# A change to a kernel

A Trainium2 kernel in raw Bass. Each change is traced through the code before it is run; then its result is given, and at the end why.

## The inputs

From the reference program:

~~~python
kernel_name = 'mk_adj_preln_d4_adj_r2_0abb9e'
~~~

The reference program's inputs, by name, type and shape:

~~~text
x: float32 [2048, 128]
adj: float32 [2048, 2048]
L0_gnn_W: float32 [128, 128]
L0_gnn_b: float32 [128]
L1_gnn_W1: float32 [64, 128]
L1_gnn_W2: float32 [64, 64]
L1_gnn_W3: float32 [64, 128]
L1_gnn_U1: float32 [2, 128, 128]
L1_gnn_U2: float32 [2, 128, 128]
L1_gnn_ln_g: float32 [128]
L1_gnn_ln_b: float32 [128]
L2_gnn_W: float32 [128, 128]
L3_gnn_weight: float32 [128, 128]
L3_gnn_bias: float32 [128]
~~~

## The kernel

This version passes the check below. Parts that the changes do not touch are left out, as marked.

~~~python
from contextlib import ExitStack, contextmanager
import numpy as np
import concourse.bass as bass
from concourse import mybir
ALU = mybir.AluOpType
ACT = mybir.ActivationFunctionType
AX = mybir.AxisListType
F32 = mybir.dt.float32
I32 = mybir.dt.int32
U8 = mybir.dt.uint8
P = 128
N = 2048
NT = N // P
DA = 64
BK = 512
G = BK // P
NB = NT // G
STEPS = 2
TOP_P = 0.9
LN_EPS = 1e-5
CLIP0 = 0.02
Z90 = 1.2816
D90 = 0.1755
BEND = 8.0
REACH = 1.2
REACH_HI = 1.95
SOFT = (40.0, 20.0)
AHEAD = 7.0
ROUNDING = 2e-5
LEAN = 0.2
UNIT = 2 * P
UNITS = N // UNIT
UNITS_IN = (6, 2, 0, 0, 6, 2, 0, 0)
HALF = NT // 2
ABOVE = 1.0001
TOP = 8
TIE = 8
UNSURE = 4
WINDOW = 32
SETS = 8
MAXNORM = float(np.float32(1.0 - 1e-5))
# ... lines 42 to 48 stand in the diff
        self.eng, self.sem, self.base, self.n = eng, sem, 0, 0
    def put(self, ins):
        ins.then_inc(self.sem, 1)
        self.n += 1
    def wait(self, back=0):
        self.eng.wait_ge(self.sem, self.base + self.n - back)
    def __call__(self, ins):
        self.put(ins)
        self.wait()
    def settle(self):
        self.eng.sem_inc(self.sem, 1)
        self.n += 1
    @contextmanager
    def loop(self, i, trips, each):
        at = self.base + self.n
        self.base, self.n = at + i * each, 0
        yield
        assert self.n == each, (self.n, each)
        self.base, self.n = at + trips * each, 0
def over(ap, shape):
    return ap.unsqueeze(2).to_broadcast(shape)
def gnn_kernel(nc, x, adj, W0, b0, W1, W2, W3, U1, U2, ln_g, ln_b, L2W, L3W, b3, out):
    x_rows = x.rearrange("(t p) c -> p t c", p=P)
    out_rows = out.rearrange("(t p) c -> p t c", p=P)
    adj_tiles = adj.rearrange("(t p) j -> p t j", p=P)
    keep_x1 = nc.dram_tensor("keep_x1", [N, P], F32).ap().rearrange("(t p) c -> p t c", p=P)
    keep_at = nc.dram_tensor("keep_at", [UNITS * P, NT * UNIT], F32).ap()\
        .rearrange("(u p) (j c) -> p u j c", p=P, c=UNIT)
    deg_dram = nc.dram_tensor("keep_degrees", [NT, P], F32).ap()
    with ExitStack() as ctx:
        def sb(name, shape, dt=F32):
            return ctx.enter_context(nc.sbuf_tensor(name, shape, dt))
# ... lines 81 to 89 left out
        XT = sb("XT", [P, N])
        XR = XT[:, :].rearrange("p (t c) -> p t c", c=P)
        keys = K[:, :, :].rearrange("p t c -> p (t c)")
        ST = [sb(f"ST{i}", [P, BK]) for i in range(2)]
        T = sb("T", [P, G, P])
        WT = sb("WT", [P, 9, P])
        BC = sb("BC", [P, 4, P])
        ident = sb("ident", [P, P])
        W0s = XT[:, 0:P]
        cands = [row[:, r, :] for r in (4, 5, 12, 13)]
        tied = row[:, 10, :]
        act_junk = [row[:, 8, 3 * BK:4 * BK].bitcast(U8), BC[:, :, :].rearrange("p m c -> p (m c)").bitcast(U8)]
        slab = AT[:, UNITS - 1, :, :]
        Xf = row[:, 11, :].rearrange("p (t c) -> p t c", c=P)
        unit_st = [row[:, 8, 2 * BK + q * UNIT:2 * BK + (q + 1) * UNIT] for q in range(2)]
        tops = [row[:, 9, (m + 1) * BK:(m + 1) * BK + SETS * G * TOP].rearrange("p (k e) -> p k e", k=G)
                for m in range(2)]
        lists = row[:, 9, 3 * BK:4 * BK]
        L, LS = [lists[:, m * G * WINDOW:(m + 1) * G * WINDOW].rearrange("p (k e) -> p k e", k=G) for m in range(2)]
        CUT, MK = [row[:, 9, m * BK + BK // 2:m * BK + BK // 2 + G * (WINDOW - 1)].rearrange("p (k e) -> p k e", k=G)
                   for m in (1, 2)]
        V, CU = [lists[:, BK // 2 + m * G * TOP:BK // 2 + (m + 1) * G * TOP].rearrange("p (k e) -> p k e", k=G)
                 for m in range(2)]
        junks = [row[:, 10, k * BK:(k + 1) * BK].bitcast(U8) for k in range(G)]
        xa_rows = row[:, 6, :].rearrange("p (t c) -> p t c", c=P)
        xaT = row[:, 7, :]
        stg = [row[:, 8, i * BK:(i + 1) * BK] for i in range(2)]
        xa2T = row[:, 9, 0:BK]
        M = EA[:, 2, :].rearrange("p (t c) -> p t c", c=P)
        xs = EA[:, 1, 0:BK]
        hs = EA[:, 1, BK:2 * BK]
# ... lines 121 to 139 left out
        soft, num, den, pa, pb, ahead, seen8, after, f_old = [se[:, m, :] for m in range(9)]
        odd_group = row[:, 9, 2 * BK - 9 * G:2 * BK].rearrange("p (m k) -> p m k", k=G)
        guesses = [se[:, 9:18, :], odd_group]
        Lw = sb("Lw", [P, G])
        below = sb("below", [P, 2, G])
        is_neg = sb("is_neg", [P, G], I32)
        sZ = sb("sZ", [P, 2, G])
        br = sb("br", [P, 8, G])
        new = sb("new", [P, 6, G])
        whalf = sb("whalf", [P, 2, G])
        Fv = sb("Fv", [P, G])
        up = sb("up", [P, G], I32)
        dn = sb("dn", [P, G], I32)
        uf = sb("uf", [P, G])
        ne = sb("ne", [P, G])
        bi = sb("bi", [P, 1], I32)
        s4 = sb("s4", [P, 6, G])
        clip = sb("clip", [P, 3])
        fl = sb("fl", [P, 32], I32)
        ft = sb("ft", [P, 32], I32)
        ones = sb("ones", [P, WINDOW])
        Sk = sb("Sk", [P, G])
        rS = sb("rS", [P, 2, G])
        h3_rows = [T, U[:, 3 * G:4 * G, :]]
        kept_pos = [U[:, G * (q + 1):G * (q + 2), :] for q in range(2)]
        hy = EA[:, 1, 2 * BK:2 * BK + 12 * NT].rearrange("p (m t) -> p m t", t=NT)
        sqj = EA[:, 3, 0:BK].rearrange("p (k c) -> p k c", c=P)
        hm = EA[:, 1, 2 * BK + 12 * NT:2 * BK + 13 * NT].bitcast(I32)
        PS = ctx.enter_context(nc.psum_tensor("PS", [P, 8, BK], F32))
        def bank(b):
            return PS[:, b, :]
        def halves(b):
# ... lines 172 to 190 stand in the diff
         ksum_ok, mean_mm, mean_ok, lnz_ok, gap_ok, guess_steps, guess_ok,
         cs_ok, at_saved, un_half, un_st, un_t, un_row, un_pr, un_z, th_ok, sum_ok, roots_ok, fin_sq, bias_ok, h2_t, h2_st, hw_mm, x2_ok, mask_ok,
         ln_steps, ln_sq, ln_var, ln_pow, ln_root, ln_y, ln_t, ln_ts, ln_x, ln_x2, h2_act, diag_ok, early_in, x2_dma) = [sem(n) for n in names.split()]
        slab_in = [sem(f"slab_in{i}") for i in range(2)]
        nat_in = [sem(f"nat_in{i}") for i in range(G)]
        nat_eb = [sem(f"nat_eb{i}") for i in range(G)]
        nat_ring = [sem(f"nat_ring{i}") for i in range(3)]
        x1_dma = [sem(f"x1_dma{i}") for i in range(NB)]
        at_back = [sem(f"at_back{i}") for i in range(NB)]
        out_done = [sem(f"out_done{i}") for i in range(2)]
        one_from = {"pe": (s_mm, h_t, ps_t, xc_mm, mx_mm, h3_t),
                    "act": (h_st, s_out, ps_st, mx_sb), "dve": (ps_row,)}
        def start_at_one(eng, name):
            for s in one_from[name]:
                eng.sem_inc(s, 1)
        BOTH = (0, NB)
        MEANS = P
        LN_ROOTS = 3 * NB + 8
        AHEAD_BLOCKS = NB - 1
        RING = G * AHEAD_BLOCKS
        LN_ORDER = ((0, 0), (0, 1), (1, 0), (1, 1), (2, 0), (2, 1))
        ORDER = (2, 3, 1, 0)
        FRONT = (NT // 2, NT)
        REAR = (0, NT // 2)
        FINAL = (4, 5, 0, 3)
        ring = [row[:, r, :] for r in (14, 15, 11)]
        IN_EA = range(2 * G - 1, RING - 1)
        def natural(t):
            if t in IN_EA:
                return EA[:, t - IN_EA[0], :]
            return ring[t % 3] if t < RING else EB[:, t % G, :]
# ... lines 222 to 236 left out
        def row_sum_done(t):
            by_act = sum(summed_by_act(s) for s in range(t + 1))
            return (nat_act, by_act) if summed_by_act(t) else (nat_sum, t + 1 - by_act)
        def half(gi, k):
            return 4 * (k % 2) if gi in BOTH else 0
        def sums_by(gi, m=0):
# ... lines 243 to 245 left out
        def thresholds_by(gi, m=0):
# ... lines 247 to 249 left out
        raw = hr
        small = [(W0s, W0), (BC[:, B0, :], b0.unsqueeze(0).to_broadcast([P, P])), (raw[0:DA, 0, :], W1),
                 (raw[0:DA, 1, :], W3), (raw[0:DA, 2, 0:DA], W2), (raw[:, 3, :], U1[0]), (raw[:, 4, :], U1[1]),
                 (raw[:, 5, :], U2[0]), (raw[:, 6, :], U2[1]), (raw[:, 7, :], L2W), (raw[:, 8, :], L3W)]
# ... lines 254 to 256 left out
        def _(sp):
            for s in range(G):
                sp.dma_start(EA[:, s, :], adj_tiles[:, s, :]).then_inc(nat_in[s], 16)
                if s == 0:
                    sp.dma_start(K[:, :, :], x_rows).then_inc(in_x, 16)
            for t in range(G, NT):
                done, count = row_sum_done(t - G)
                sp.wait_ge(at_t, 4 * (t - G + 1))
# ... lines 265 to 267 left out
            sp.dma_start(deg_dram, ST[1][0:NT, 0:P]).then_inc(deg_d1, 16)
            sp.wait_ge(deg_d1, 16)
            sp.wait_ge(at_t, 4 * NT)
            sp.dma_start(EA[:, 3, :], deg_dram.rearrange("t p -> (t p)").unsqueeze(0).to_broadcast([P, N]))\
              .then_inc(deg_d2, 16)
            sp.wait_ge(at_out, 4 * NT + 4)
            with sp.Fori(0, UNITS) as u:
                sp.dma_start(keep_at[:, bass.ds(u, 1), :, :], AT[:, bass.ds(u, 1), :, :]).then_inc(at_saved, 16)
            for b in range(NB):
                sp.wait_ge(x1_ok, b + 1)
# ... lines 278 to 305 left out
            sp.wait_ge(exp_ok, 2 * NT)
            sp.dma_start(K[:, :, :], keep_x1).then_inc(late_in, 16)
# ... lines 308 to 314 left out
            for n, src in ((1, ln_g), (2, ln_b), (3, b3)):
                sp.dma_start(BC[:, n, :], src.unsqueeze(0).to_broadcast([P, P])).then_inc(bc_dma, 16)
# ... lines 317 to 339 left out
        def _(pool):
            pool.memset(ident[:, :], 0.0).then_inc(pool_steps, 1)
            pool.wait_ge(pool_steps, 1)
            pool.affine_select(out=ident[:, :], in_=ident[:, :], compare_op=ALU.not_equal, fill=1.0, base=0,
                               pattern=[[-1, P]], channel_multiplier=1).then_inc(ident_ok, 1)
            pool.memset(ex[:, 0, :], -0.5).then_inc(expo_ok, 1)
            pool.memset(ex[:, 1, :], 0.5).then_inc(expo_ok, 1)
            pool.wait_ge(ident_ok, 1)
            pool.wait_ge(expo_ok, 2)
            def power(dst, src, e, n, count):
                pool.wait_ge(pw_in, count)
                pool.tensor_tensor(dst, src, ex[:, e, 0:n], ALU.pow).then_inc(pw_out, 1)
# ... lines 352 to 372 left out
            for gi in range(STEPS * NB):
                if gi == STEPS * NB - 1:
                    pool.wait_ge(un_z, 2 * UNITS)
                    pool.wait_ge(early_in, 3 * 16)
                    pool.tensor_tensor(WT[:, U1T, :], ident[:, :], early_g, ALU.mult).then_inc(diag_ok, 1)
                    pool.wait_ge(diag_ok, 1)
                    norm_root(0)
                pool.wait_ge(exp_ok, G * gi + G)
# ... lines 381 to 409 left out
            pool.wait_ge(pw_out, n + 1)
# ... lines 411 to 416 left out
                power(sm[:, 2:4, :].rearrange("p a b -> p (a b)"), sm[:, 0:2, :].rearrange("p a b -> p (a b)"),
                      1, 2 * G, n + 1 + b)
        @block.tensor
        def _(pe):
            def turn(dst, src):
                p = src.shape[0]
                return pe.transpose(dst, src, ident[0:p, 0:p])
            start_at_one(pe, "pe")
            pe.wait_ge(ident_ok, 1)
            with pe.Fori(0, NB) as i:
                for s in range(G):
                    t = i * G + s
                    pe.wait_ge(nat_in[s], 16 * (i + 1))
                    for b in range(4):
                        pe.wait_ge(at_out, 4 * t + b + 1)
                        for k in range(4):
                            j = 4 * b + k
                            tr = turn(bank(4 + b)[:, k * P:(k + 1) * P], EA[:, s, j * P:(j + 1) * P])
                        tr.then_inc(at_t, 1)
                    if s == 2:
                        pe.wait_ge(h_ready, i + 1)
                        pe.wait_ge(h_st, 1 + i)
                        for k in range(4):
                            tr = turn(bank(0)[:, k * P:(k + 1) * P], T[:, k, :])
                        tr.then_inc(h_t, 1)
                    if s == 3:
                        pe.wait_ge(h_st, 1 + i + 1)
                        pe.wait_ge(s_out, 1 + i)
                        pe.wait_ge(in_small, 16 * len(small))
                        for k in range(4):
                            mm = pe.matmul(bank(1)[:, k * P:(k + 1) * P], ST[0][:, k * P:(k + 1) * P], W0s,
# ... lines 448 to 453 stand in the diff
            for k in range(4):
                turn(bank(5)[:, k * P:(k + 1) * P], raw[:, 4 + k, :])
            turn(bank(6)[:, 0:P], raw[:, 8, :]).then_inc(wt_t, 1)
            pe.wait_ge(nd_ok, 1)
            turn(bank(2)[0:NT, 0:P], nd[:, :]).then_inc(deg_t, 1)
            def first_rows(b):
                q = b % 2
                pe.wait_ge(ps_st, 1 + b + 1)
                if b > 0:
                    pe.wait_ge(ps_row, 1 + b)
                for k in range(4):
                    tr = turn(bank(6)[:, k * P:(k + 1) * P], ST[q][:, k * P:(k + 1) * P])
                tr.then_inc(ps_t, 1)
            def unit_sums(u):
                p, c = u // UNITS, u % UNITS
                if u == UNITS:
                    pe.wait_ge(un_row, UNITS)
                if u > 0:
                    pe.wait_ge(un_st, u)
                    pe.wait_ge(un_row, min(u, UNITS))
                left = hr if p == 0 else Xf
                for j in range(NT):
                    if j % HALF == 0:
                        pe.wait_ge(slab_in[j // HALF], 16 * (u + 1))
                    mm = pe.matmul(bank(6)[:, 2 * P:4 * P], left[:, j, :], slab[:, j, :],
                                   start=(j == 0), stop=(j == NT - 1))
                    if j == HALF - 1:
                        mm.then_inc(un_half, 1)
                    if j == 0:
                        for k in range(2):
                            pe.matmul(bank(6)[:, (2 + k) * P:(3 + k) * P], left[:, 2 * c + k, :], ident[:, :],
                                      start=False, stop=False)
                mm.then_inc(un_half, 1)
            def unit_rows(u):
                p, c = u // UNITS, u % UNITS
                st = unit_st[u % 2]
                pe.wait_ge(un_st, u + 1)
                if p == 0:
                    for k in range(2):
                        tr = turn(bank(6)[:, (2 + k) * P:(3 + k) * P], st[:, k * P:(k + 1) * P])
                    tr.then_inc(un_t, 1)
                if u > 0:
                    pe.wait_ge(un_z, u)
                for k in range(2):
                    mm = pe.matmul(bank(7)[:, (2 + k) * P:(3 + k) * P], st[:, k * P:(k + 1) * P], WT[:, U1T + p, :],
# ... lines 499 to 505 stand in the diff
                    pe.wait_ge(h_st, 1 + NB)
                    pe.wait_ge(s_out, 1 + NB)
                    pe.wait_ge(deg_s, 1)
                for k in range(4):
                    tr = turn(bank(b)[:, k * P:(k + 1) * P], hr[:, 4 * b + k, :])
# ... lines 511 to 522 stand in the diff
                for j in range(NT):
                    if b == 0 and j % G == 0:
                        pe.wait_ge(y_ok, j // G + 1)
                    mm = pe.matmul(halves(4 + b % 2), R[:, j, :], AT[:, 2 * b:2 * b + 2, j, :],
                                   start=(j == 0), stop=(j == NT - 1))
                    if 0 < b < NB - 1 and j == 3:
                        first_rows(b - 1)
                    if b == NB - 1 and j in MEANWHILE:
                        MEANWHILE[j]()
# ... lines 532 to 538 stand in the diff
            def queries(step, g):
                src = XT if step == 0 else xaT
                gi = NB * step + g
                if gi - 1 in BOTH:
                    pe.wait_ge(exp_ok, G * gi)
                if gi > 0:
                    pe.wait_ge(q_out, gi)
                if gi > 2:
                    pe.wait_ge(z_ok, G * (gi - 1 if gi == NB + 1 else gi - 2))
                issued = units_by(NB * step + (1 if g == 3 else 0))
                if g == 2:
# ... lines 550 to 556 stand in the diff
                pe.wait_ge(ksum_ok, step + 1)
                if gi > 0:
                    pe.wait_ge(mean_ok, gi)
                for k in range(G):
                    mm = pe.matmul(bank(6)[:, MEANS + G * (gi % 2) + k:MEANS + G * (gi % 2) + k + 1],
                                   ST[1][:, k * P:(k + 1) * P], ksum[:, :], start=True, stop=True)
                mm.then_inc(mean_mm, 1)
            def logit_part(to, k, n):
                half_rows = slice(0, DA) if n % 2 == 0 else slice(DA, P)
                return pe.matmul(bank(to + n), ST[1][half_rows, k * P:(k + 1) * P],
                                 keys[half_rows, n * BK:(n + 1) * BK], start=True, stop=True)
            def logits(step, g, k):
                gi = NB * step + g
                pe.wait_ge(q_out, gi + 1)
                if gi in BOTH:
                    used = G * gi + k - 1 if k > 1 else G * gi
                else:
                    used = G * gi + k
                if used > 0:
                    pe.wait_ge(exp_ok, used)
                if gi in BOTH and k == 1:
                    pe.wait_ge(mean_ok, gi + 1)
                for n in range(4):
                    mm = logit_part(half(gi, k), k, n)
                mm.then_inc(logits_ok, 1)
            def unit(step, g, u, early=False):
                pe.wait_ge(mean_ok, NB * step + (2 if early else min(g + 3, NB)))
                if step + g > 0:
                    pe.wait_ge(z_ok, G * (NB * step + g))
                unit_sums(u)
                unit_rows(u)
            def result_turned(step, g, k):
# ... lines 589 to 593 left out
                pe.wait_ge(q_out, min(gi + 3, NB + 1 if step == 0 else 2 * NB))
                src = xa_rows[:, G * g + k, :] if step == 0 else T[:, k, :]
                turn(bank(7)[:, 0:P], src).then_inc(ex_turned, 1)
            def projected(step, g, k):
                pe.wait_ge(exT_ok, G * (NB * step + g) + k + 1)
                aT = xaT[:, (G * g + k) * P:(G * g + k + 1) * P] if step == 0 else xa2T[:, k * P:(k + 1) * P]
                pe.matmul(bank(7)[:, P:2 * P], aT, WT[:, U2T + step, :], start=True, stop=False)
# ... lines 601 to 604 left out
            def attend(step, g, k, between=None, normed=None):
# ... lines 606 to 616 left out
                def turns(b):
# ... lines 618 to 622 left out
                    for n in range(4):
                        j = 4 * b + n
                        tr = turn(bank(4 + b % 2)[:, n * P:(n + 1) * P], cands[k][:, j * P:(j + 1) * P])
# ... lines 626 to 660 left out
            def rows_turned(b, h):
# ... lines 662 to 665 left out
                    pe.wait_ge(ln_x2, G)
                if b < 2:
                    pe.wait_ge(z_ok, NT + G * (b + 1) + h)
                for k in range(2):
                    tr = turn(turned_at(b, h)[:, k * P:(k + 1) * P], R[:, G * b + 2 * h + k, :])
                tr.then_inc(ln_t, 1)
            def rows_summed(b, h):
                pe.wait_ge(ln_ts, 2 * b + h + 1)
                if b == 0:
                    pe.wait_ge(early_in, 3 * 16)
                    pe.wait_ge(diag_ok, 1)
                elif b == 1:
                    pe.wait_ge(late_in, 16)
                else:
                    pe.wait_ge(z_ok, NT + RING)
                own = x1_first[:, 2 * h:2 * h + 2, :] if b == 0 else K[:, G * b + 2 * h:G * b + 2 * h + 2, :]
                for k in range(2):
                    to = summed_at(b, h)[:, k * P:(k + 1) * P]
                    pe.matmul(to, ST[0][:, (2 * h + k) * P:(2 * h + k + 1) * P], WT[:, U1T, :], start=True, stop=False)
                    pe.matmul(to, ident[:, :], own[:, k, :], start=False, stop=False)
                    mm = pe.matmul(to, ident[:, :], early_b, start=False, stop=True)
                mm.then_inc(ln_x, 1)
            def multiplied(t):
                here, count = natural_in(t)
                pe.wait_ge(here, count)
                if t < RING:
                    pe.wait_ge(h2_act, G * (t // G + 1))
                else:
                    pe.wait_ge(h2_ok, 1 + (t - RING) // 2)
                for n in range(4):
                    mm = pe.matmul(bank(n), hr[:, t, :], natural(t)[:, n * BK:(n + 1) * BK],
                                   start=(t == 0), stop=(t == NT - 1))
# ... lines 698 to 704 stand in the diff
                    for n in range(3):
                        pe.wait_ge(k_out, n + 1)
                        logit_part(0, 0, n)
                        if n < 2:
                            logit_part(4, 1, n)
                    hr_turned(3)
                    keys_of(3)
                    pe.wait_ge(k_out, 4)
                    logit_part(0, 0, 3).then_inc(logits_ok, 1)
                    means(0, 0)
                    logit_part(4, 1, 3)
                    pe.wait_ge(mean_ok, 1)
                    logit_part(4, 1, 2).then_inc(logits_ok, 1)
                    for k in range(2, G):
                        logits(0, 0, k)
                else:
                    later_keys(3)
                    pe.wait_ge(k_out, NB + 4)
                    logit_part(0, 0, 3).then_inc(logits_ok, 1)
                    means(1, 0)
                    for n in (0, 1, 3):
                        logit_part(4, 1, n)
                    pe.wait_ge(mean_ok, NB + 1)
                    logit_part(4, 1, 2).then_inc(logits_ok, 1)
                    for k in range(2, G):
                        logits(1, 0, k)
                queries(step, 1)
                means(step, 1)
                logits(step, 1, 0)
                for g in range(NB):
                    more = g < NB - 1
                    if step == 0 and not more:
                        pe.wait_ge(exp_ok, NT)
# ... lines 738 to 756 left out
                    if gi == 2 * NB - 2:
                        pe.wait_ge(exp_ok, 2 * NT)
                        for t in range(3):
                            multiplied(t)
                if step == 0:
                    later_keys(2)
                    pe.wait_ge(q_out, NB + 1)
                    for n in range(3):
                        pe.wait_ge(k_out, NB + n + 1)
# ... lines 766 to 780 left out
            def h2_turned(b):
                for k in range(4):
                    tr = turn(bank(4 + b)[:, k * P:(k + 1) * P], hr[:, b * G + k, :])
# ... lines 784 to 794 left out
            for n in range(NB):
                pe.wait_ge(m_st, n + 1)
                pe.wait_ge(h2_st, n + 1)
                for k in range(4):
                    mm = pe.matmul(bank(4 + n)[:, k * P:(k + 1) * P], ST[n % 2][:, k * P:(k + 1) * P],
                                   WT[:, L2WT, :], start=True, stop=True)
                mm.then_inc(m_t, 1)
            def own_part(b):
                for k in range(4):
                    mm = pe.matmul(bank(b)[:, k * P:(k + 1) * P], XT[:, (b * G + k) * P:(b * G + k + 1) * P],
                                   WT[:, L2WT, :], start=True, stop=True)
                mm.then_inc(hw_mm, 1)
            def combined(i, part):
                q = i % 2
                if part == 0:
                    pe.wait_ge(ps_st, 1 + NB + i + 1)
                    pe.wait_ge(ps_row, 1 + NB + i)
                    for k in range(4):
                        tr = turn(bank(6)[:, k * P:(k + 1) * P], ST[q][:, k * P:(k + 1) * P])
                    tr.then_inc(ps_t, 1)
                elif part == 1:
                    pe.wait_ge(h3_ok, i + 1)
                    pe.wait_ge(x2_ok, NB)
                    for k in range(4):
                        tr = turn(bank(1)[:, k * P:(k + 1) * P], h3_rows[q][:, k, :])
                    tr.then_inc(h3_t, 1)
                else:
                    pe.wait_ge(h3_st, 1 + i)
                    pe.wait_ge(mx_sb, 1 + i)
                    for k in range(4):
                        mm = pe.matmul(bank(2)[:, k * P:(k + 1) * P], hs[:, k * P:(k + 1) * P], WT[:, L3WT, :],
# ... lines 826 to 844 left out
            def last_rows(b):
# ... lines 846 to 850 left out
                for k in range(4):
                    tr = turn(bank(6 + q)[:, k * P:(k + 1) * P], ST[q][:, k * P:(k + 1) * P])
# ... lines 853 to 870 left out
        @block.scalar
        def _(act):
            def settle():
                act.sem_inc(act_steps, 1)
            def copy(dst, src):
                return act.activation(dst, src, ACT.Copy)
            start_at_one(act, "act")
            act.preload_act_table_set("natural_log_exp_and_others")
            for dst, src in small:
                act.dma_start(dst, src).then_inc(in_small, 16)
            act.sem_inc(at_out, 4)
            row_junk = ST[1][:, :].bitcast(U8)
            for i in range(NB):
                for s in range(G):
                    t = i * G + s
                    if summed_by_act(t):
                        done, count = row_sum_done(t)
                        act.wait_ge(nat_in[s], 16 * (i + 1))
                        if count > 1:
                            act.wait_ge(done, count - 1)
                        act.activation(row_junk, EA[:, s, :], ACT.Copy, accum_out=nd[:, t:t + 1]).then_inc(done, 1)
                    for b in range(4):
                        act.wait_ge(at_t, 4 * t + b + 1)
                        settle()
                        copy(AT[:, bass.ds(2 * i + s // 2, 1), 4 * b:4 * b + 4, s % 2 * P:s % 2 * P + P]
                             .rearrange("p u j c -> p (u j) c"), rows(4 + b)).then_inc(at_out, 1)
                    if s == 2:
                        act.wait_ge(h_t, 1 + i + 1)
                        act.wait_ge(s_mm, 1 + i)
                        copy(ST[0][:, :], bank(0)).then_inc(h_st, 1)
                    if s == 3:
                        act.wait_ge(s_mm, 1 + i + 1)
# ... lines 903 to 919 stand in the diff
                        act.wait_ge(sums, j - 1)
                    act.activation(EA[:, j % 2, :].rearrange("p (u c) -> p u c", c=UNIT), AT[:, :, j, :], ACT.Copy,
                                   accum_out=cs[:, j:j + 1]).then_inc(sums, 1)
            def first_out(b):
                act.wait_ge(ps_mm, b + 1)
                act.wait_ge(ps_t, 1 + b - 1)
                copy(ST[b % 2][:, :], bank(4 + b % 2)).then_inc(ps_st, 1)
            def hr_turned(b):
                act.wait_ge(h_t, 1 + NB + b + 1)
                copy(XT[:, b * BK:(b + 1) * BK], bank(b)).then_inc(h_st, 1)
            def keys_of(step, n):
                act.wait_ge(k_mm, 4 * step + n + 1)
                act.activation(keys[:, n * BK:(n + 1) * BK], bank(n), ACT.Copy,
                               accum_out=ksum4[:, n:n + 1]).then_inc(k_out, 1)
            act.wait_ge(deg_d1, 16)
            SUMS_BY = (0, 6, 11, 16)
            for b in range(NB - 1):
                column_sums(SUMS_BY[b], SUMS_BY[b + 1])
                first_out(b)
            hr_turned(0)
            hr_turned(1)
# ... lines 941 to 946 stand in the diff
            copy(ST[1][:, :], bank(7)).then_inc(q_out, 1)
            for n in range(2, NB):
                if n == 3:
                    hr_turned(3)
                act.wait_ge(x1_dma[n], 16)
                keys_of(0, n)
# ... lines 953 to 958 stand in the diff
                act.wait_ge(un_half, 2 * u + 2)
                if u > 1:
                    act.wait_ge(un_pr, u - 1)
                copy(unit_st[u % 2], bank(6)[:, 2 * P:4 * P]).then_inc(un_st, 1)
            def unit_rows(u):
                p, c = u // UNITS, u % UNITS
                if p == 0:
                    act.wait_ge(un_t, u + 1)
                    for k in range(2):
                        j = 2 * c + k
                        o = act.activation(Xf[:, j, :], bank(6)[:, (2 + k) * P:(3 + k) * P], ACT.Copy,
                                           scale=ri[:, j:j + 1])
                    o.then_inc(un_row, 1)
                act.wait_ge(un_pr, u + 1)
                for k in range(2):
                    j = 2 * c + k
                    o = act.activation((R if p == 0 else XR)[:, j, :], bank(7)[:, (2 + k) * P:(3 + k) * P], ACT.Copy,
                                       scale=ri[:, j:j + 1])
                o.then_inc(un_z, 1)
            def unit(u):
                unit_sums(u)
                unit_rows(u)
            def exponential(step, g, k):
                gi = NB * step + g
                E = EA if g % 2 == 0 else EB
                if k == 0 and gi > 1:
                    act.wait_ge(root_ok, gi - 1)
                    act.wait_ge(kept_ok, gi - 1)
                if k == 0 and gi == 1:
                    act.wait_ge(at_saved, 16 * UNITS)
                act.wait_ge(negmax_ok, G * gi + k + 1)
                b = half(gi, k)
                act.activation(E[:, k, :], PS[:, b:b + 4, :].rearrange("p a b -> p (a b)"), ACT.Exp,
                               bias=negmax[:, g % 2, k:k + 1],
                               accum_out=Z[:, g % 2, k:k + 1]).then_inc(exp_ok, 1)
                if k == G - 1:
                    act.wait_ge(exp_ok, G * gi + G)
# ... lines 996 to 1019 left out
            def attend(step, g, k, between=None, normed=None, inside=None):
                gi = NB * step + g
                def result_out(k):
                    c = G * gi + k
                    act.wait_ge(ex_turned, c + 1)
                    dst = xaT[:, (G * g + k) * P:(G * g + k + 1) * P] if step == 0 else xa2T[:, k * P:(k + 1) * P]
                    copy(dst, bank(7)[:, 0:P]).then_inc(exT_ok, 1)
# ... lines 1027 to 1030 left out
                    if step == 0:
                        copy(R[:, t, :], bank(7)[:, P:2 * P]).then_inc(z_ok, 1)
# ... lines 1033 to 1038 left out
                for b in range(4):
# ... lines 1040 to 1043 left out
                    copy(stg[b % 2], bank(4 + b % 2)).then_inc(e_copied, 1)
# ... lines 1045 to 1058 left out
            def squared_rows(b, src):
                bt = slice(b * G, (b + 1) * G)
                w(act.activation(Dn[:, bt], rs[:, bt], ACT.Copy, scale=-1.0 / P))
                for k in range(G):
                    t = b * G + k
                    act.activation(hr[:, t, :], src[:, k, :], ACT.Square, bias=Dn[:, t:t + 1],
# ... lines 1065 to 1083 left out
            def turned_out(b, h):
# ... lines 1085 to 1087 left out
                copy(ST[0][:, 2 * h * P:2 * (h + 1) * P], turned_at(b, h)).then_inc(ln_ts, 1)
# ... lines 1089 to 1104 left out
            for step in range(STEPS):
                if step == 1:
                    keys_of(1, 3)
# ... lines 1108 to 1113 left out
                for g in range(NB):
# ... lines 1115 to 1125 left out
                    elif step == 0:
                        keys_of(1, 0)
                        keys_of(1, 1)
# ... lines 1129 to 1164 left out
                if step == 0:
                    keys_of(1, 2)
# ... lines 1167 to 1179 left out
            for b in range(NB):
                act.wait_ge(h2_t, b + 1)
                copy(XT[:, b * BK:(b + 1) * BK], bank(4 + b)).then_inc(h2_st, 1)
            for n in range(NB):
# ... lines 1184 to 1186 left out
                copy(ST[n % 2][:, :], bank(n)).then_inc(m_st, 1)
            def function(dst, src, f, n, **k):
                act.wait_ge(af_in, n)
                act.activation(dst, src, f, **k).then_inc(af_out, 1)
# ... lines 1191 to 1198 left out
            for i in range(NB + 1):
                if i == NB - 1:
                    logs(FRONT, 1)
                if i > 0:
# ... lines 1203 to 1206 left out
                    copy(hs, bank(1)).then_inc(h3_st, 1)
# ... lines 1208 to 1213 left out
                if i < NB:
                    act.wait_ge(ps_mm, NB + i + 1)
                    act.wait_ge(ps_t, 1 + NB + i - 1)
                    copy(ST[i % 2][:, :], bank(4 + i % 2)).then_inc(ps_st, 1)
                if i > 0:
# ... lines 1219 to 1223 left out
                    copy(M[:, b * G:(b + 1) * G, :], rows(2)).then_inc(mx_sb, 1)
# ... lines 1225 to 1229 left out
            for b in range(NB):
# ... lines 1231 to 1233 left out
                copy(ST[q][:, :], bank(FINAL[b])).then_inc(ps_st, 1)
                act.wait_ge(ps_row, 1 + 2 * NB + b + 1)
                if b > 0:
                    act.wait_ge(pw_out, LN_ROOTS + 1 + b)
# ... lines 1238 to 1243 left out
        def _(dve):
            v = Steps(dve, dve_steps)
# ... lines 1246 to 1255 left out
            def squares(c, sq):
# ... lines 1257 to 1260 left out
                ts(sm[:, 2, :], sm[:, 0, :], 1.0 / P, ALU.mult, LN_EPS, ALU.add).then_inc(pw_in, 1)
            def scaled(dst, c, count):
                dve.wait_ge(pw_out, count)
# ... lines 1264 to 1266 left out
                dve.sem_inc(h_ready, 1)
# ... lines 1268 to 1271 left out
            dve.wait_ge(in_x, 16)
            dve.wait_ge(expo_ok, 2)
            sq_early = XT[:, BK:2 * BK].rearrange("p (k c) -> p k c", c=P)
            for i in range(NB):
                for s in range(G):
                    t = i * G + s
                    if not summed_by_act(t):
                        dve.wait_ge(nat_in[s], 16 * (i + 1))
                        total(nd[:, t:t + 1], EA[:, s, :]).then_inc(nat_sum, 1)
                    if s == 0:
                        dve.wait_ge(h_t, 1 + i)
                        xb = K[:, i * G:(i + 1) * G, :]
                        v(total(sm[:, 0, :], xb))
                        v(ts(sm[:, 1, :], sm[:, 0, :], 1.0 / P, ALU.mult))
                        v(tt(T[:, :, :], xb, over(sm[:, 1, :], GP), ALU.subtract))
                    if s == 1:
                        squares(T, sq_early)
                    if s == 2:
                        scaled(T, T, i + 1)
            for done, count in (row_sum_done(NT - 2), row_sum_done(NT - 1)):
                dve.wait_ge(done, count)
            dve.sem_inc(nd_ok, 1)
            v(ts(rs[:, :], nd[:, :], 1.0, ALU.add))
            dve.sem_inc(pw_in, 2)
            v(dve.reciprocal(ri[:, :], rs[:, :]))
            n = NB + 2
            dve.wait_ge(pw_out, n - 1)
            dve.wait_ge(s_out, 1 + NB)
            for b in range(NB):
                Rb = R[:, b * G:(b + 1) * G, :]
                tt(Rb, Rb, over(Dn[:, b * G:(b + 1) * G], GP), ALU.mult).then_inc(y_ok, 1)
            dve.wait_ge(s_mm, 1 + NB)
            dve.wait_ge(y_ok, NB)
            v(tt(XR, R[:, :, :], over(Dn[:, :], [P, NT, P]), ALU.mult))
            v(tt(XR, XR, BC[:, B0, :].unsqueeze(1).to_broadcast([P, NT, P]), ALU.add))
            dve.wait_ge(wt_ok, 6)
            v(tt(WT[:, L2WT, :], WT[:, L2WT, :], ident[:, :], ALU.add))
            v(ts(WT[:, L2WT, :], WT[:, L2WT, :], 0.45, ALU.mult))
            dve.wait_ge(deg_d2, 16)
            dve.wait_ge(at_out, 4 * NT + 4)
            sq_mid = EA[:, 2, 0:BK].rearrange("p (k c) -> p k c", c=P)
            junk0 = EA[:, 2, BK:2 * BK].bitcast(U8).rearrange("p (u c) -> p u c", c=UNIT)
            degrees = EA[:, 3, :].rearrange("p (u c) -> p u c", c=UNIT)
            last_junk = T[:, :, :].rearrange("p k c -> p (k c)").bitcast(U8).rearrange("p (u c) -> p u c", c=UNIT)
            def edges(j0, j1):
                for j in range(j0, j1):
                    v(stt(junk0 if j < NT - 1 else last_junk, AT[:, :, j, :], 1.0, ALU.mult, degrees, ALU.mult, accum_out=es[:, j:j + 1]))
            EDGES_BY = (4, 7, 10, 12, 13)
            edges(0, EDGES_BY[0])
            dve.wait_ge(h_t, 1 + NB)
            for b in range(NB):
                xb = K[:, b * G:(b + 1) * G, :]
                dve.wait_ge(ps_t, 1 + b + 1)
                for k in range(G):
                    t = b * G + k
                    v.put(stt(T[:, k, :], rows(6)[:, k, :], Dn[:, t:t + 1], ALU.mult, XR[:, t, :], ALU.add))
                v.wait()
                dve.sem_inc(ps_row, 1)
                for k in range(G):
                    v.put(stt(xb[:, k, :], T[:, k, :], 0.0, ALU.max, xb[:, k, :], ALU.add,
                              accum_out=sm[:, 0, k:k + 1]))
                v.wait()
                dve.sem_inc(x1_ok, 1)
                v(ts(sm[:, 1, :], sm[:, 0, :], 1.0 / P, ALU.mult))
                v(tt(T[:, :, :], xb, over(sm[:, 1, :], GP), ALU.subtract))
                squares(T, sq_mid)
                scaled(hr[:, b * G:(b + 1) * G, :], T, n + 1 + b)
                edges(EDGES_BY[b], EDGES_BY[b + 1])
            n += NB
            def edge_degrees():
                nonlocal n
                dve.wait_ge(sums, NT)
                v(dve.reciprocal(es[:, :], es[:, :]))
                dve.sem_inc(cs_ok, 1)
                tt(cs[:, :], cs[:, :], es[:, :], ALU.mult).then_inc(pw_in, 1)
# ... lines 1347 to 1363 left out
            def row_max(gi, k, odd=0):
                par, b = gi % 2, half(gi, odd)
                dve.wait_ge(logits_ok, G * gi + k + 1)
                v(dve.tensor_reduce(mxv[:, odd:odd + 1], PS[:, b:b + 4, :], AX.XY, ALU.max))
                ts(negmax[:, par, bass.ds(k, 1)], mxv[:, odd:odd + 1], -1.0, ALU.mult).then_inc(negmax_ok, 1)
# ... lines 1369 to 1383 left out
            def guess_gap(gi):
                par = gi % 2
                dve.wait_ge(mean_ok, gi + 1)
                dve.wait_ge(negmax_ok, G * gi + G)
# ... lines 1388 to 1392 left out
            def guess_first(gi):
                q = guess_of[gi % 2]
                dve.wait_ge(exp_ok, G * gi + G)
# ... lines 1396 to 1487 left out
            def more_rounds(E, gi, window):
                load_more()
                with dve.While(lambda: dve.snap(more[0])):
                    w = Dyn(round_steps, rounds, 38)
# ... lines 1492 to 1775 left out
            for step in range(STEPS):
                dve.wait_ge(k_out, 4 * (step + 1))
# ... lines 1778 to 1787 left out
            dve.wait_ge(late_in, 16)
            dve.wait_ge(h2_act, RING)
            dve.wait_ge(bc_dma, 3 * 16)
            sq = [ST[q][:, :].rearrange("p (k c) -> p k c", c=P) for q in range(2)]
# ... lines 1792 to 1796 left out
            def squared(x0, scratch, q):
# ... lines 1798 to 1802 left out
                dve.sem_inc(pw_in, 1)
            def biased(b):
                v(tt(K[:, tiles(b), :], K[:, tiles(b), :], BC[:, LNB, :].unsqueeze(1).to_broadcast(GP), ALU.add))
            def pair_squared(x0, scratch, q, cols):
# ... lines 1807 to 1811 left out
                dve.sem_inc(pw_in, 1)
            def normed_pair(b, h):
# ... lines 1814 to 1821 left out
                dve.wait_ge(pw_out, n + 1 + 2 * h)
# ... lines 1823 to 1833 left out
                dve.wait_ge(pw_out, n + 2 + 2 * h)
# ... lines 1835 to 1896 left out
            def hyper_second(cols, outs, count):
# ... lines 1898 to 1925 left out
                dve.sem_inc(pw_in, 1)
                v.put(tt(h(4), h(4), h(7), ALU.mult))
                v(tt(h(6), h(6), h(8), ALU.mult))
                dve.wait_ge(pw_out, count)
# ... lines 1930 to 1943 left out
            for i in range(NB):
# ... lines 1945 to 1960 left out
                dve.wait_ge(pw_out, n + 1 + i)
# ... lines 1962 to 1978 left out
            for b in range(NB):
# ... lines 1980 to 1990 left out
                dve.sem_inc(pw_in, 1)
                dve.wait_ge(pw_out, n + 1 + b)
# ... lines 1993 to 2025 left out
~~~

## The check

Each version is built for the chip and then run in the instruction-level simulator with its race detector on. The run must end, and the outputs must be finite and agree with the reference within bounds. A version can fail by a data race, a semaphore race, a deadlock, NaN or inf, wrong values, a read of memory that it has not written, or a refusal by the build. The simulator fills memory that was never written with NaN and refuses most reads of bytes that still belong to an earlier tile. The race detector takes semaphore waits and drains, with what follows from them, as order. Queue order serves between TensorE's matmuls and transposes, except in the row-tile case below; on another engine it does not order a compute instruction's write after an earlier compute instruction's read, whatever the distance. It also counts as data races, when nothing orders them, two engines on one PSUM bank and 32-partition quadrant, reads included; two matmuls from different row tiles of one tiling mode into one bank and quadrant; and two Pool instructions in which different Q7 cores both read or both write the same 16 partitions, the cores being counted from each operand's start partition. A wait on an engine's compute instruction covers its earlier compute instructions. Most reads of SBUF or PSUM bytes last written under another tensor's name are refused, padding included.

## Change 1, to the kernel above

~~~diff
--- before.py
+++ after.py
@@ -42,7 +42,7 @@
 CLIP = float(np.float32(1.0 - 1e-7))
 ATANH_MAXNORM = 0.5 * float(np.log((1.0 + MAXNORM) / (1.0 - MAXNORM)))
 TINY = 1e-15
-QT, W3T, W2T, U1T, U2T, L2WT, L3WT = 0, 1, 2, 3, 5, 7, 8
+W1T, W3T, W2T, U1T, U2T, L2WT, L3WT = 0, 1, 2, 3, 5, 7, 8
 B0, LNG, LNB, B3 = 0, 1, 2, 3
 class Steps:
     def __init__(self, eng, sem):
@@ -172,19 +172,19 @@
             return PS[:, b, :].rearrange("p (a c) -> p a c", c=UNIT)
         def rows(b):
             return PS[:, b, :].rearrange("p (k c) -> p k c", c=P)
-        names = """in_x in_small ident_ok expo_ok wt_t wt_ok qw_mm nat_sum nat_act at_t at_out pw_in pw_out h_ready h_t h_st
+        names = """in_x in_small ident_ok expo_ok wt_t wt_ok nat_sum nat_act at_t at_out pw_in pw_out h_ready h_t h_st
             s_mm s_out nd_ok deg_t deg_s deg_d1 deg_d2 y_ok ps_mm ps_st ps_t ps_u ps_row ps_z z_dma
-            sums x1_ok late_in dve_steps act_steps pool_steps k_mm k_out q_mm q_out
+            sums x1_ok late_in dve_steps act_steps pool_steps k_mm k_out t1_mm t1_out q_mm q_out
             logits_ok negmax_ok exp_ok round_steps kept_ok e_turned e_copied ex_mm ex_ok
             ex_turned exT_ok z_mm z_ok m_mm h2_ok m_st m_t xc_ok xc_t xc_st xc_mm h3_ok h3_t h3_st
             mx_mm mx_sb af_in af_out out_ok bc_dma root_ok z_summed h3_sq mx_sq
             sure_steps ksum_ok mean_mm mean_ok lnz_ok gap_ok guess_steps guess_ok
             cs_ok at_saved un_half un_st un_t un_row un_pr un_z th_ok sum_ok roots_ok fin_sq bias_ok h2_t h2_st hw_mm x2_ok mask_ok
             ln_steps ln_sq ln_var ln_pow ln_root ln_y ln_t ln_ts ln_x ln_x2 h2_act diag_ok early_in x2_dma"""
-        (in_x, in_small, ident_ok, expo_ok, wt_t, wt_ok, qw_mm, nat_sum, nat_act, at_t, at_out, pw_in, pw_out,
+        (in_x, in_small, ident_ok, expo_ok, wt_t, wt_ok, nat_sum, nat_act, at_t, at_out, pw_in, pw_out,
          h_ready, h_t, h_st, s_mm, s_out, nd_ok, deg_t, deg_s, deg_d1, deg_d2, y_ok, ps_mm, ps_st,
          ps_t, ps_u, ps_row, ps_z, z_dma, sums, x1_ok, late_in, dve_steps, act_steps, pool_steps,
-         k_mm, k_out, q_mm, q_out, logits_ok, negmax_ok, exp_ok, round_steps,
+         k_mm, k_out, t1_mm, t1_out, q_mm, q_out, logits_ok, negmax_ok, exp_ok, round_steps,
          kept_ok, e_turned, e_copied, ex_mm, ex_ok, ex_turned, exT_ok, z_mm, z_ok,
          m_mm, h2_ok, m_st, m_t, xc_ok, xc_t, xc_st, xc_mm, h3_ok, h3_t, h3_st, mx_mm, mx_sb, af_in,
          af_out, out_ok, bc_dma, root_ok, z_summed, h3_sq, mx_sq, sure_steps,
@@ -448,6 +448,7 @@
                                            start=True, stop=True)
                         mm.then_inc(s_mm, 1)
             pe.wait_ge(at_out, 4 * NT + 4)
+            turn(bank(4)[:, 0:DA], raw[0:DA, 0, :])
             turn(bank(4)[:, P:P + DA], raw[0:DA, 1, :])
             turn(bank(4)[0:DA, 2 * P:2 * P + DA], raw[0:DA, 2, 0:DA])
             turn(bank(4)[:, 3 * P:4 * P], raw[:, 3, :])
@@ -499,7 +500,6 @@
                                    start=True, stop=True)
                 mm.then_inc(un_pr, 1)
             pe.wait_ge(wt_ok, 6)
-            pe.matmul(bank(3)[:, 0:DA], raw[0:DA, 0, :], WT[0:DA, W2T, 0:DA], start=True, stop=True).then_inc(qw_mm, 1)
             def hr_turned(b):
                 pe.wait_ge(h_ready, NB + b + 1)
                 if b == 0:
@@ -511,12 +511,16 @@
                 tr.then_inc(h_t, 1)
             def keys_of(n):
                 pe.wait_ge(h_st, 1 + NB + n + 1)
-                pe.matmul(bank(n), WT[:, W3T, :], XT[:, n * BK:(n + 1) * BK], start=True, stop=True).then_inc(k_mm, 1)
+                pe.matmul(bank(n), WT[:, W3T, :], XT[:, n * BK:(n + 1) * BK],
+                          start=True, stop=True).then_inc(k_mm, 1)
             def first_query():
-                pe.wait_ge(wt_ok, 8)
-                pe.matmul(bank(7), WT[:, QT, :], XT[:, 0:BK], start=True, stop=True).then_inc(q_mm, 1)
+                pe.matmul(bank(7)[0:DA, :], WT[:, W1T, 0:DA], XT[:, 0:BK], start=True, stop=True).then_inc(t1_mm, 1)
+            def second_query():
+                pe.wait_ge(t1_out, 1)
+                pe.matmul(bank(7), WT[0:DA, W2T, :], ST[0][0:DA, :], start=True, stop=True)\
+                  .then_inc(q_mm, 1)
             MEANWHILE = {3: lambda: first_rows(2), 4: lambda: hr_turned(0), 5: lambda: hr_turned(1),
-                         7: lambda: keys_of(0), 8: lambda: keys_of(1)}
+                         7: lambda: keys_of(0), 8: lambda: keys_of(1), 9: first_query}
             for b in range(NB):
                 if b > 1:
                     pe.wait_ge(ps_st, 1 + b - 1)
@@ -532,7 +536,7 @@
                 mm.then_inc(ps_mm, 1)
             hr_turned(2)
             first_rows(NB - 1)
-            first_query()
+            second_query()
             keys_of(2)
             def units_by(gi):
                 return sum(UNITS_IN[:gi])
@@ -550,7 +554,11 @@
                     issued += min(G, UNITS_IN[NB * step])
                 if issued > 0:
                     pe.wait_ge(un_z, issued)
-                pe.matmul(bank(7), WT[:, QT, :], src[:, g * BK:(g + 1) * BK], start=True, stop=True).then_inc(q_mm, 1)
+                pe.matmul(bank(7)[0:DA, :], WT[:, W1T, 0:DA], src[:, g * BK:(g + 1) * BK], start=True, stop=True)\
+                  .then_inc(t1_mm, 1)
+                pe.wait_ge(t1_out, gi + 1)
+                pe.matmul(bank(7), WT[0:DA, W2T, :], ST[0][0:DA, :], start=True, stop=True)\
+                  .then_inc(q_mm, 1)
             def means(step, g):
                 gi = NB * step + g
                 pe.wait_ge(q_out, gi + 1)
@@ -698,7 +706,8 @@
                 mm.then_inc(m_mm, 1)
             def later_keys(n):
                 pe.wait_ge(exT_ok, G * (n + 1))
-                pe.matmul(bank(n), WT[:, W3T, :], xaT[:, n * BK:(n + 1) * BK], start=True, stop=True).then_inc(k_mm, 1)
+                pe.matmul(bank(n), WT[:, W3T, :], xaT[:, n * BK:(n + 1) * BK],
+                          start=True, stop=True).then_inc(k_mm, 1)
             for step in range(STEPS):
                 if step == 0:
                     pe.wait_ge(q_out, 1)
@@ -903,17 +912,16 @@
                         settle()
                         copy(R[:, blk_tiles(i), :], rows(1)).then_inc(s_out, 1)
             act.wait_ge(wt_t, 1)
+            copy(WT[:, 0, 0:DA], bank(4)[:, 0:DA]).then_inc(wt_ok, 1)
             for h in range(2):
                 copy(WT[:, W3T, h * DA:(h + 1) * DA], bank(4)[:, P:P + DA]).then_inc(wt_ok, 1)
-            copy(WT[0:DA, 2, 0:DA], bank(4)[0:DA, 2 * P:2 * P + DA]).then_inc(wt_ok, 1)
+            for h in range(2):
+                copy(WT[0:DA, W2T, h * DA:(h + 1) * DA], bank(4)[0:DA, 2 * P:2 * P + DA]).then_inc(wt_ok, 1)
             copy(WT[:, 3, :], bank(4)[:, 3 * P:4 * P]).then_inc(wt_ok, 1)
             copy(WT[:, 4:8, :], rows(5)).then_inc(wt_ok, 1)
             copy(WT[:, 8, :], bank(6)[:, 0:P]).then_inc(wt_ok, 1)
             act.wait_ge(deg_t, 1)
             copy(ST[1][0:NT, 0:P], bank(2)[0:NT, 0:P]).then_inc(deg_s, 1)
-            act.wait_ge(qw_mm, 1)
-            for h in range(2):
-                copy(WT[:, QT, h * DA:(h + 1) * DA], bank(3)[:, 0:DA]).then_inc(wt_ok, 1)
             def column_sums(j0, j1):
                 for j in range(j0, j1):
                     if j > 1:
@@ -941,6 +949,8 @@
             for n in range(2):
                 act.wait_ge(x1_dma[n], 16)
                 keys_of(0, n)
+            act.wait_ge(t1_mm, 1)
+            copy(ST[0][0:DA, :], bank(7)[0:DA, :]).then_inc(t1_out, 1)
             first_out(NB - 1)
             hr_turned(2)
             act.wait_ge(q_mm, 1)
@@ -953,6 +963,8 @@
             act.wait_ge(sums, NT)
             def queries(step, g):
                 gi = NB * step + g
+                act.wait_ge(t1_mm, gi + 1)
+                copy(ST[0][0:DA, :], bank(7)[0:DA, :]).then_inc(t1_out, 1)
                 act.wait_ge(q_mm, gi + 1)
                 copy(ST[1][:, :], bank(7)).then_inc(q_out, 1)
             def unit_sums(u):
~~~

### Trace

Step 1. The hunks in order.
- Hunk 1 renames column 0 of WT from QT to W1T.
- Hunk 2 drops semaphore `qw_mm` and adds `t1_mm` and `t1_out`, in both the string and the tuple.
- Hunk 3 adds a PE transpose of `raw[0:DA, 0, :]` into bank 4, columns 0:64.
- Hunk 4 removes the PE product of W1 and W2T into bank 3 and its `qw_mm` increment.
- Hunk 5 reformats `keys_of`, makes `first_query` a 64-row product into bank 7 and adds `second_query`. `first_query` moves to MEANWHILE at j = 9.
- Hunk 6 puts `second_query()` after `first_rows(NB - 1)`.
- Hunk 7 makes the later `queries` two matmuls through ST[0][0:DA].
- Hunk 8 only reformats `later_keys`.
- Hunk 9 changes ACT's copies into WT: one for W1T, two for W3T, two for W2T, then columns 3, 4:8 and 8. The QT copies go.
- Hunks 10 and 11 add ACT copies from bank 7 to ST[0][0:DA], with `t1_out`.

Step 2. Names. The string loses `qw_mm` and gains `t1_mm t1_out` after `k_out`; the tuple does the same at the same place. The one waiter on `qw_mm` was the removed ACT wait, and its one increment is the removed matmul. No printed line still uses QT or `qw_mm`.

Step 3. The new transpose. `turn(bank(4)[:, 0:DA], raw[0:DA, 0, :])` takes 64 partitions by 128 columns and gives 128 by 64, with identity 64 by 64. Columns 0:64 are disjoint from P:P+DA. PE has waited `at_out` 4*NT+4, so ACT has finished reading bank 4. `raw` was loaded under `in_small`, which PE waited for in the loop. W1 is in the list `small`. This is sound.

Step 4. The arithmetic. Before, QT = W1^T W2^T, used as the stationary operand, gave W2 W1 x. Now `WT[:, W1T, 0:DA]` (128 by 64) against XT[:, 0:BK] gives W1 x, 64 by 512. Then `WT[0:DA, W2T, :]` (64 by 128, two copies of W2^T) gives W2 W1 x on both halves of the partitions. The logits for odd n read partitions 64..127 of ST[1], so the duplication is needed and is present. Both outputs are 512 fp32 columns, one bank.

Step 5. Bank 7 and ST[0] for the first query. ACT's `first_out(2)` writes ST[0], and PE's `first_rows(2)` reads it at j = 3 of b = 3. `first_query` follows at j = 9, and ACT overwrites ST[0][0:DA] only after `act.wait_ge(t1_mm, 1)`, which covers the earlier transposes. XT[:, 0:BK] is ready, since `keys_of(0)` at j = 7 waited for `h_st` 1+NB+1. W1T is the first `wt_ok` increment and PE has waited for 6. `second_query` waits for `t1_out` 1, so ACT has finished reading bank 7 before PE overwrites it.

Step 6. Can this deadlock? ACT's order is keys 0 and 1, the t1 copy, `first_out(3)`, `hr_turned(2)`, then the `q_mm` wait. PE's order is keys 0 and 1, `first_query`, the end of b = 3 with `ps_mm`, `hr_turned(2)`, `first_rows(3)`, `second_query`. Each ACT wait on PE is met by an earlier PE instruction that does not need ACT's next one. `first_rows(3)` needs `ps_st` 5, which `first_out(3)` gives before ACT blocks on `q_mm`. No cycle appears.

Step 7. Later queries. For gi = 1, PE waits `q_out` 1, writes bank 7 rows 0:64 and makes `t1_mm` 2. ACT waits for 2, copies, and makes `t1_out` 2; PE waits for gi + 1 = 2. For gi = 7 the values are 8 and 8. The previous PE read of ST[0] is covered by `t1_mm`. The late LayerNorm use of ST[0] comes through `turned_out`; whether its first write can precede query 7 rests partly on omitted lines, but ACT queue positions and `t1_mm` bound the printed ones.

Step 8. The `wt_ok` count. Before, the increments were W3T 1 and 2, W2T 3, column 3 at 4, columns 4:8 at 5, column 8 at 6, then QT 7 and 8. A wait for 6 meant that columns 1 to 8 were all written. Now: W1T is 1, W3T 2 and 3, W2T 4 and 5, column 3 is 6, `copy(WT[:, 4:8, :], rows(5))` is 7, column 8 is 8. The waits are unchanged: `pe.wait_ge(wt_ok, 6)` and `dve.wait_ge(wt_ok, 6)`. Is anything from 7 or 8 used behind them?

Step 9. PE behind its wait. The keys use W3T (2 and 3) and the queries use W1T and W2T (1, 4, 5). U1T is column 3, increment 6. U2T and L2WT are read much later, after ACT results such as `h_st` that follow all eight copies. PE is covered. The old wait for 8 vanished with QT and closed nothing else.

Step 10. DVE behind its wait. The next line is `v(tt(WT[:, L2WT, :], WT[:, L2WT, :], ident[:, :], ALU.add))` with L2WT = 7. ACT writes column 7 in the copy that makes increment 7, and six increments say nothing of it. Does another earlier DVE wait cover it? `s_out` 1+NB and `s_mm` 1+NB come from the NB loop, before ACT's `wt_t` wait. `nd_ok` is DVE's own. `pw_out` n-1 is Pool's power on degree data, and `y_ok` is DVE's own. `in_x`, `expo_ok` and `h_t` are earlier still. `deg_d2`, whose chain passes through `deg_s` after all the WT copies, and `at_out` 4*NT+4 stand below the two L2WT instructions. So the ACT write of WT[:, 7, :] has no order with DVE's read and write of it.

Step 11. What shows first? DVE does the R products and two full XR passes before this, so in simulated time ACT may well have written column 7 already; then values are right and only the missing order remains. If DVE came early, it would read unwritten NaN. The detector takes semaphore waits and drains, with what follows from them, as order, and none lies between these two, so the missing edge is reported if ACT's copy comes first. The four omitted lines 1268 to 1271 stand before the main DVE loop, ahead of `in_x`, so a wait on these copies there would block the loop that feeds them.

Step 12. Weighing. The query path, banks, shapes and waits hold. The inserted copies shift column 4:8 from increment 5 to 7 while DVE still waits for 6, and this is certain on every schedule. The forecast is a data race on WT column L2WT between ACT's copy and DVE's add; an unwritten read is the less likely form.

Verdict before the run: it fails with a data race (chance of passing: 4 in 100).

### Result

The version failed with a data race.

~~~text
PsumBankConflict: PSUM bank conflict (core 0): PE WRITE(PS) and the earlier Activation READ(PS) both use PSUM bank 5, partitions 0-31, and nothing orders them: the earlier instruction is Activation instruction #92 and engine PE is only synchronized with Activation instructions through #91.
Prior Instruction I-3805 : ACT Activation out=[dt.float32@WT_set+512:[[1152, 128], [1, 512]]] in=[dt.float32@PS_set+2560:[[4096, 128], [1, 512]], 0, 1, 0] func=ActivationFunctionType.Copy  update:S[wt_ok]++1
Current Instruction I-604 :  PE Matmult out=[dt.float32@PS_set+2560:[[4096, 128], [1, 512]]] in=[dt.float32@AT_set+8192:[[32768, 128], [4096, 2], [1, 256]], dt.float32@R_set:[[2048, 128], [1, 128]]] start_tensor_calc=True stop_tensor_calc=False tile_size=(128, 128) tile_position=(0, 0) 
~~~

## Trying a fix

The refused access is PE's matmul I-604 into bank 5 (PS_set+2560 is 5 times 512), the b = 1 product of AT and R with j = 0. The earlier one is Activation #92, I-3805, `copy(WT[:, 4:8, :], rows(5))`, which reads bank 5 and writes from WT column 4. The change's extra W1T and W2T copies make it increment 7 of `wt_ok`, while `pe.wait_ge(wt_ok, 6)` ends at #91, the column 3 copy. Step 9 looked only at WT readers and missed the bank. The column 8 copy out of bank 6 is increment 8, equally uncovered before `first_rows`. Step 10's L2WT race in DVE is the same slip. Both waits must count all eight copies; raising them there keeps the new query path and the order of the copies.

~~~diff
--- before.py
+++ after.py
@@ -500,5 +500,5 @@
                                    start=True, stop=True)
                 mm.then_inc(un_pr, 1)
-            pe.wait_ge(wt_ok, 6)
+            pe.wait_ge(wt_ok, 8)
             def hr_turned(b):
                 pe.wait_ge(h_ready, NB + b + 1)
@@ -1317,5 +1317,5 @@
             v(tt(XR, R[:, :, :], over(Dn[:, :], [P, NT, P]), ALU.mult))
             v(tt(XR, XR, BC[:, B0, :].unsqueeze(1).to_broadcast([P, NT, P]), ALU.add))
-            dve.wait_ge(wt_ok, 6)
+            dve.wait_ge(wt_ok, 8)
             v(tt(WT[:, L2WT, :], WT[:, L2WT, :], ident[:, :], ALU.add))
             v(ts(WT[:, L2WT, :], WT[:, L2WT, :], 0.45, ALU.mult))
~~~

A count of 8 covers ACT's last WT copy, so banks 4, 5 and 6 are read out before PE writes them again and column 7 is written before DVE adds to it. The eight copies need only `wt_t`, which PE increments before its wait, so no deadlock follows. The remaining risk is a hidden fault in the two-stage queries, such as a use of ST[0] or bank 7 in left-out lines; the printed waits order the visible uses. Chance of passing: 86 in 100.

The patched version passed the check.

The run confirms the pair of waits, not run on a chip, as a cure that keeps the two-stage queries; neither was tested alone. "Both waits must count all eight copies" is false: 7 covers bank 5 and column 7. Bank 6 is not "equally uncovered before `first_rows`": `pe.wait_ge(ps_st, 1 + b + 1)` needs `first_out(0)`, which ACT runs after the column 8 copy. In the original the wait for 6 covered the column 8 copy too, so a wait for 8 holds the two engines up to the same last copy as the original did.

## Why change 1 failed

The rule is in the check and on the Trainium skill's "PSUM — Partial Sum Buffer" page: two engines on one bank and quadrant must be ordered, reads included. In the passing kernel the copy that reads bank 5 was the fifth increment, so a wait for 6 covered it. No other wait does: `y_ok` follows none of ACT's WT copies, and the first `ps_st` wait comes at j = 3 of b = 1, after the j = 0 product. That page says such an overlap raises PSUM_COLLISION and returns wrong data, so the kernel can fail on a chip too, though the b = 0 products may often hide it (not run).

The trace in hindsight. The outcome was right, but the reported pair was missed. Step 8 decided it: eight increments, waits still at 6. Step 9's "PE is covered" checked only PE's reads of WT, not its write of bank 5. Step 12's "banks, shapes and waits hold" fails for the same reason, and it named only WT column L2WT. The DVE race of step 10 follows from the same count and the printed waits, but the failing run stopped at the PE conflict, so it is not shown. The patched version closes it with 8. Step 7 left the later use of ST[0] partly to omitted lines; the pass shows no fault there in the simulator.

To carry over. When a change inserts increments into a counted run of copies, recount every wait on that semaphore by engine. For each wait check the PSUM banks that the copies read as well as the SBUF data they write.
